# A change to a kernel

A Trainium2 kernel in raw Bass. Each change is traced through the code before it is run; then its result is given, and at the end why.

## The inputs

From the reference program:

~~~python
kernel_name = 'mk_conv_preact_d1_conv_nchw256_r2_ec796a'
_drawn_inputs = setup_inputs
def setup_inputs(seed: int=0):
    np.random.seed(seed)
    _w = jnp.asarray
    def _rec_inputs():
        import jax
        import jax.numpy as jnp
        _gk = jax.random.key(seed)
        x = -0.0002928 + 1 * jax.random.normal(jax.random.fold_in(_gk, 1), (4, 128, 32, 32), jnp.float32)
        return x
    x = _rec_inputs()
    def _L0_conv_setup():
        import jax, jax.numpy as jnp
        import numpy as np
        THRESHOLD = 10.0
        K = 24
        EPS = 1e-09
        BN_EPS = 1e-05
        key = jax.random.key(seed)
        k0, k1, k2, k3 = jax.random.split(key, 4)
        B, C, H, W = (4, 128, 32, 32)
        x = jax.random.normal(k0, (B, C, H, W), jnp.float32)
        fc_w = jax.random.normal(k1, (C, C), jnp.float32) * (1.0 / np.sqrt(C))
        fc_b = jax.random.normal(k2, (C,), jnp.float32) * 0.01
        dist_w = jax.random.normal(k3, (32, C), jnp.float32) * (1.0 / np.sqrt(C))
        bn_gamma = jnp.ones((C,), jnp.float32)
        bn_beta = jnp.zeros((C,), jnp.float32)
        return {'x': x, 'fc_w': fc_w, 'fc_b': fc_b, 'dist_w': dist_w, 'bn_gamma': bn_gamma, 'bn_beta': bn_beta}
    _L0_conv_all = _L0_conv_setup()
    _L0_conv_in = {k: v for k, v in _L0_conv_all.items() if k in ('fc_w', 'fc_b', 'dist_w', 'bn_gamma', 'bn_beta')}
    del _L0_conv_all
    return {'x': x, 'L0_conv_fc_w': _L0_conv_in['fc_w'], 'L0_conv_fc_b': _L0_conv_in['fc_b'], 'L0_conv_dist_w': _L0_conv_in['dist_w'], 'L0_conv_bn_gamma': _L0_conv_in['bn_gamma'], 'L0_conv_bn_beta': _L0_conv_in['bn_beta']}
def setup_inputs(seed=0):
    import zlib
    import numpy as np
    out = dict(_drawn_inputs(seed))
    spreads = {'L0_conv_bn_gamma': (1.0, 0.2), 'L0_conv_bn_beta': (0.0, 0.1)}
    factors = {}
    for name, (base, spread) in spreads.items():
        noise = np.random.default_rng([zlib.crc32(name.encode()), seed]).standard_normal(out[name].shape)
        drawn = base * np.exp(spread * noise) if base else spread * noise
        out[name] = jnp.asarray(drawn.astype(out[name].dtype))
    for name, factor in factors.items():
        out[name] = (out[name] * factor).astype(out[name].dtype)
    return out
~~~

## The kernel

This version passes the check below. Parts that the changes do not touch are left out, as marked.

~~~python
from contextlib import ExitStack
import concourse.bass as bass
from concourse import mybir
from concourse.alu_op_type import AluOpType as ALU
import numpy as np
ACT = mybir.ActivationFunctionType
AX = mybir.AxisListType
F32 = mybir.dt.float32
BF16 = mybir.dt.bfloat16
F32R = mybir.dt.float32r
I32 = mybir.dt.int32
P = 128
B, C, N, E = 4, 128, 1024, 32
TILES = N // P
ALL = B * TILES
HALF = N // 2
TH = TILES // 2
PIECES = 3
T_PIECES = 2
NEAREST = 24
CHUNK = 64
CHUNKS = N // CHUNK
GROUP = 4
GN_EPS, BN_EPS, DEG_EPS = 1e-5, 1e-5, 1e-9
assert GN_EPS == BN_EPS
KEYS = 8
HS = TILES
THRS = 4
FLAGS = 4
XBUFS = 3
AHEAD = 4
SCALE_STEP = 3
EMB_STEPS = {0: 1, 5: 2, 10: 3}
X_MIDDLE = {1: (0, 1), 4: (1, 0), 5: (1, 1), 10: (2, 0), 12: (2, 1), 20: (3, 0), 21: (3, 1)}
X_LOW = {2: (0, 1), 4: (1, 0), 5: (1, 1), 11: (2, 0), 13: (2, 1), 20: (3, 0), 21: (3, 1)}
WIDEN_STEPS = {6: (0, 1), 7: (2, 3), 8: (4, 5), 10: (6,), 11: (7,)}
X_STEPS = {3: [(1, 0)], 4: [(1, 1)], 8: [(2, 0)], 9: [(2, 1)], 18: [(3, 0), (3, 1)]}
T_BLOCKS = HALF // (C + 1)
T_BANKS = -(-TILES // T_BLOCKS)
ROWS = E + 2
SECOND = P // 2
LAST_IN = -float(np.nextafter(np.float32(100), np.float32(200))) / 2
FIRST_OUT = -float(np.nextafter(np.float32(-2 * LAST_IN), np.float32(200))) / 2
UNDER = 2 * P - 0.5
UNDER_LAST = P - 0.5
UNDER_BITS = int(np.float32(UNDER).view(np.int32))
UNDER_LAST_BITS = int(np.float32(UNDER_LAST).view(np.int32))
STEEP = 2.0 ** 80
KEY_SCALE = float(np.nextafter(np.float32(1), np.float32(0))) * STEEP
SELF_NOISE = 2.0 ** -11
SELF_MOST = 49.0
LOWEST = -3.0e38
HIGHEST = -1.0e-20
C_GROUP, C_IDENT, C_SQ, C_LR = 0, P, 2 * P, 3 * P
C_ONE = C_LR + 4
C_END = C_ONE + 1
def constants():
    c = np.zeros((P, C_END), np.float32)
    c[:, C_GROUP:C_GROUP + P] = np.kron(np.eye(P // GROUP), np.full((GROUP, GROUP), 1.0 / GROUP))
    c[:, C_IDENT:C_IDENT + P] = np.eye(P)
    c[:, C_ONE] = 1.0
    for row in (0, SECOND):
        for copy in (0, SECOND):
            c[row:row + E, C_SQ + copy + E:C_SQ + copy + E + 2] = -0.5
        c[row:row + E, C_LR] = c[row:row + E, C_LR + 2] = 1.0
        c[row + E, C_LR + 1] = c[row + E + 1, C_LR] = 1.0
        c[row + E, C_LR + 2] = c[row + E + 1, C_LR + 3] = 1.0
    return c
def halves():
    return [(h, slice(h * HALF, (h + 1) * HALF)) for h in range(2)]
def build(nc, x, fc_wT, fc_b, dist_wide, gamma, beta, const, norm_rows, inv_rows, out):
    ctx = ExitStack()
    with ctx:
        def sb(name, shape, dt=F32):
            return ctx.enter_context(nc.sbuf_tensor(name, shape, dt))
        def ps(name, shape, dt=F32):
            return ctx.enter_context(nc.psum_tensor(name, shape, dt))
        def sem(name):
            return ctx.enter_context(nc.semaphore(name))
# ... lines 80 to 82 left out
        cst = sb("cst", [P, C_END])
# ... lines 84 to 86 left out
        bias = sb("bias", [P, 1])
# ... lines 88 to 96 left out
        minus_half = sb("minus_half", [P, 2])
        warm = sb("warm", [P, 1])
        filler = sb("filler", [P, HALF], BF16)
        esq = sb("esq", [P, HALF])
        left = sb("left", [P, 2, N])
        right = sb("right", [P, 2, HALF])
        nsq = sb("nsq", [P, B, TILES])
# ... lines 104 to 108 left out
        key = sb("key", [P, KEYS, N])
# ... lines 110 to 118 left out
        H = sb("H", [P, HS, N], BF16)
        HT = sb("HT", [P, TILES, TILES, P], BF16)
# ... lines 121 to 132 left out
        pg = ps("pg", [P, 2, HALF])
        pt = ps("pt", [P, T_BANKS, HALF])
        po = ps("po", [P, 2, HALF])
        misc = ps("misc", [P, HALF])
        names = ("const_in d_in w_in x_in0 x_in1 x_in23 out_done setup ones_cols gstat gmean gdm gvar gsd gscale "
                 "xn0_ready xn_ready filled drained po_filled po_drained e_sq n_filled l_made r_made norm_out "
                 "x_hi x_res x_mid "
                 "x_lo limited signed marked flagged flag_read noise_made key_used h_ready h_used t_scaled t_hi "
                 "t_lo widened widened_last gvar_in bn_var rdv_ready rdv_out dvb_in spread dvb_made o_ready o_used y_ready step slow_step stats_done bn_sd "
                 "bn_affine silu_done summed filler_set").split()
        s = {n: sem("s_" + n) for n in names}
        norm_in = [sem(f"s_norm_in{b}") for b in range(B)]
        ht_in = [sem(f"s_ht_in{t}") for t in range(TILES)]
        def x_cols(b, t, q, wide=C):
            at = q * C + (q > 0)
            return xp[:, b % XBUFS, t, at:at + wide]
        T_GROUPS = [[(0, 3), (3, 1)], [(4, 2), (6, 2)]]
        def flag_at(g):
            row = g % FLAGS * (P // FLAGS)
            return misc[row:row + 1, 0:1]
        def least_at(g):
            row = g % FLAGS * (P // FLAGS)
            return least[row:row + 1, 0:1]
        g_sums = [misc, misc, pt[:, 0, :]]
        block = ctx.enter_context(nc.Block())
        first_pairs = [("key", 0, t) for t in range(AHEAD)]
        def pairs_of_step(b, t):
            got = []
            k = b * TILES + t + AHEAD
            if k < ALL:
                got.append(("key", k // TILES, k % TILES))
            if (B - 1, 0) in X_STEPS.get(b * TILES + t, []):
                got.append(("x", B - 1, 0))
            return got
        pair = {f: p for p, f in enumerate(first_pairs + [f for b in range(B) for t in range(TILES)
                                                           for f in pairs_of_step(b, t)])}
        po_pair = {("emb", 0): 0, ("x", 0): 1, ("emb", 1): 2, ("x", 1): 3, ("emb", 2): 4, ("x", 2): 5, ("emb", 3): 6}
        def x_bank(b, h):
            return (po if ("x", b) in po_pair else pg)[:, h, :]
        GATHER = {(b, t): (b - 1, n) for b in range(1, B)
                  for t, n in ((4, 8), (5, 8), (6, 8), (7, 8))[:3 if b == B - 1 else 4]}
        GATHER.update({(B - 1, 4): (B - 2, 12), (B - 1, 5): (B - 2, 12)})
        GROUPS = [(a, a + 1) for a in range(0, ALL - 6, 2)] + [(a,) for a in range(ALL - 6, ALL)]
        LEAD = {g[0]: i for i, g in enumerate(GROUPS)}
        TAIL_OF = {g[-1]: i for i, g in enumerate(GROUPS)}
        RELEASE = {k: [] for k in range(ALL + 1)}
# ... lines 179 to 181 left out
        SCATTER = {k: [] for k in range(ALL)}
# ... lines 183 to 188 left out
        WIDEN = {k: [] for k in range(ALL)}
# ... lines 190 to 194 left out
        def parts(b):
            return [(0, HALF), (HALF, 3 * HALF // 2), (3 * HALF // 2, N)] if b == B - 1 else [(0, HALF), (HALF, N)]
        def out_bank(b, i):
            a, z = parts(b)[i]
            return (pt if b == B - 1 else po)[:, i, 0:z - a]
        SILUS = [(b, a, z) for b in range(B) for a, z in ([(0, HALF), (HALF, N)] if b == 0 else
                                                          parts(b) if b == B - 1 else [(0, N)])]
        SUMS = [(b, a, z) for b in range(B) for a, z in parts(b)]
        def silus_before(b, z):
            return 1 + [sb == b and sa < z <= sz for sb, sa, sz in SILUS].index(True)
        @block.sync
        def _(sp):
            sp.dma_start(x_sb[:, 0, 0:HALF], x[0, :, 0:HALF]).then_inc(s["x_in0"], 16)
            sp.dma_start(cst[:, :], const).then_inc(s["const_in"], 16)
            sp.wait_ge(s["x_in0"], 32)
            sp.dma_start(x_sb[:, 1, :], x[1]).then_inc(s["x_in1"], 16)
            sp.dma_start(x_sb[:, 2:B, :], x[2:B].rearrange("b c n -> c b n")).then_inc(s["x_in23"], 16)
            def norms_out(b):
                sp.wait_ge(s["r_made"], b + 1)
                sp.dma_start(norm_rows[b, :].rearrange("(h n) -> h n", h=2),
                             right[E:SECOND + E + 1:SECOND, b % 2, :]).then_inc(s["norm_out"], 16)
            def norms_in(b):
                sp.wait_ge(s["norm_out"], 16 * (b + 1))
                sp.dma_start(nsq[:, b, :], norm_rows[b, :].rearrange("(t p) -> p t", p=P),
                             allow_slow_non_contiguous=True).then_inc(norm_in[b], 16)
            def inverse_out(b):
                sp.wait_ge(s["rdv_ready"], b + 1)
                sp.dma_start(inv_rows[b, :].rearrange("(t p) -> p t", p=P), rdv[:, b, :],
                             allow_slow_non_contiguous=True).then_inc(s["rdv_out"], 16)
            def inverse_in(b):
                if b > 1:
                    sp.wait_ge(s["o_used"], 2 * (b - 1))
                sp.wait_ge(s["rdv_out"], 16 * (b + 1))
                sp.dma_start(dvb[:, b % 2, :], inv_rows[b:b + 1, :].to_broadcast([P, N])).then_inc(s["dvb_in"], 16)
            def transpose(b, t):
                k = b * TILES + t
                if b > 0:
                    sp.wait_ge(s["widened"], k - TILES + 1)
                sp.wait_ge(s["h_ready"], k + 1)
                sp.dma_start_transpose(HT[:, t, :, :], H[:, k % HS, :]).then_inc(ht_in[t], 16)
            norms_out(0)
            norms_in(0)
            norms_out(1)
            norms_in(1)
            for b in range(B):
                for t in range(TILES):
                    transpose(b, t)
                    if b > 0 and t == 0:
                        inverse_in(b - 1)
                    for step, image in EMB_STEPS.items():
                        if image > 1 and b * TILES + t == step - 1:
                            norms_out(image)
                        if image > 1 and b * TILES + t == step:
                            norms_in(image)
                    if t == TILES - 1 and b < B - 1:
                        inverse_out(b)
            for i, (b, a, z) in enumerate(SUMS):
                sp.wait_ge(s["summed"], i + 1)
                sp.dma_start(out[b, :, a:z], y[:, b, a:z]).then_inc(s["out_done"], 16)
            sp.wait_ge(s["out_done"], 16 * len(SUMS))
        @block.tensor
        def _(pe):
            ident = cst[:, C_IDENT:C_IDENT + P]
            group = cst[:, C_GROUP:C_GROUP + P]
            sqsum = cst[:, C_SQ:C_SQ + P]
            def group_means(k, a, z):
                pe.wait_ge(s["gstat"], k + 1)
                pe.matmul(g_sums[k][:, 0:z - a], group, gn_mv[:, a:z, 0], start=True, stop=True).then_inc(s["gmean"], 1)
            def group_variances(k, a, z):
                pe.wait_ge(s["gdm"], k + 1)
                pe.matmul(g_sums[k][:, B:B + z - a], group, gn_q[:, a:z], start=True, stop=True).then_inc(s["gvar"], 1)
            def bank_free(p, h):
                if p > 0:
                    pe.wait_ge(s["drained"], 2 * (p - 1) + h + 1)
            def po_free(item, h):
                if po_pair[item] > 0:
                    pe.wait_ge(s["po_drained"], 2 * (po_pair[item] - 1) + h + 1)
            def embed(b):
                pe.wait_ge(s["d_in"], 16)
                if b > 0:
                    pe.wait_ge(s["xn_ready"], b)
                else:
                    pe.wait_ge(s["xn0_ready"], 2)
                for h in range(2):
                    po_free(("emb", b), h)
                    for row, half in ((0, h), (SECOND, 1 - h)):
                        rows = slice(row, row + SECOND)
                        mm = pe.matmul(po[rows, h, :], dW[:, rows], xn[:, b, half * HALF:(half + 1) * HALF], start=True,
                                       stop=False, skip_group_check=True)
                    mm.then_inc(s["po_filled"], 1)
            def norms(b):
                pe.wait_ge(s["e_sq"], b + 1)
                for h in range(2):
                    for row, half in ((0, h), (SECOND, 1 - h)):
                        rows = slice(row, row + SECOND)
                        src = slice(half * SECOND, half * SECOND + E)
                        mm = pe.matmul(po[rows, h, :], sqsum[src, rows], esq[src, :], start=False, stop=True,
                                       skip_group_check=True)
                    mm.then_inc(s["n_filled"], 1)
            def fill_x(b, h):
                if b == 0:
                    pe.wait_ge(s["w_in"], 16 * 4)
                if ("x", b) in po_pair:
                    po_free(("x", b), h)
                else:
                    bank_free(pair["x", b, 0], h)
                for i in range(TH):
                    n = h * HALF + i * P
                    mm = pe.matmul(x_bank(b, h)[:, i * C:(i + 1) * C], xn[:, b, n:n + P], wT[:, :], start=True, stop=True,
                                   skip_group_check=True)
                mm.then_inc(s["po_filled" if ("x", b) in po_pair else "filled"], 1)
            def fill_key(b, t):
                p = pair["key", b, t]
                if t == 0:
                    pe.wait_ge(s["r_made"], b + 1)
                    pe.wait_ge(s["l_made"], 2 * b + 2)
                for h in range(2):
                    bank_free(p, h)
                    rows = slice(h * SECOND, (h + 1) * SECOND)
                    at = (t * P + h * HALF) % N
                    pe.matmul(pg[:, h, :], left[rows, b % 2, at:at + P], right[rows, b % 2, :],
                              start=True, stop=True).then_inc(s["filled"], 1)
            def flag(k):
                pe.wait_ge(s["marked"], k + 1)
                if k in LEAD and LEAD[k] >= FLAGS:
                    pe.wait_ge(s["flag_read"], LEAD[k] - FLAGS + 1)
                g = LEAD[k] if k in LEAD else LEAD[k - 1]
                pe.matmul(flag_at(g), marks[:, k % THRS:k % THRS + 1], one_b[:, :], start=k in LEAD,
                          stop=k in TAIL_OF, skip_group_check=True).then_inc(s["flagged"], 1)
            def scatter(k):
                b, t = divmod(k, TILES)
                if t == 0:
                    pe.wait_ge(s["x_lo"], 2 * (b + 1))
                    if b == 0:
                        pe.wait_ge(s["ones_cols"], 1)
                        pe.wait_ge(s["gvar_in"], 1)
                    if b > 0:
                        pe.wait_ge(s["t_scaled"], 2 * b)
                pe.wait_ge(s["h_ready"], k + 1)
                for j in range(TILES):
                    lhs = H[:, k % HS, j * P:(j + 1) * P]
                    at = j % T_BLOCKS * (C + 1)
                    for q in range(PIECES):
                        wide = C + 1 if q == 0 else C
                        mm = pe.matmul(pt[:, j // T_BLOCKS, at:at + wide], lhs, x_cols(b, t, q, wide),
                                       start=(t == 0 and j % T_BLOCKS == 0 and q == 0),
                                       stop=(t == TILES - 1 and q == PIECES - 1), skip_group_check=True)
                mm.then_inc(s["h_used"], 1)
            gathered = [0] * B
            def gather(b, n):
                for i in range(gathered[b], gathered[b] + n):
# ... lines 346 to 357 left out
                    if part == 0 and j % TH == 0:
                        pe.wait_ge(s[("t_hi", "t_lo")[q]], 2 * b + j // TH + 1)
                    mm = pe.matmul(out_bank(b, part), tp[:, q, j * C:(j + 1) * C], wide[:, h, j, a - h * HALF:z - h * HALF],
                                   start=(j == 0 and q == 0), stop=(j == TILES - 1 and q == T_PIECES - 1),
                                   skip_group_check=True)
                    if q == T_PIECES - 1 and j == TILES - 1:
                        mm.then_inc(s["o_ready"], 1)
                gathered[b] += n
            def spread_inverse(b):
                pe.wait_ge(s["rdv_ready"], b + 1)
                for h in range(2):
                    pe.wait_ge(s["drained"], 2 * (len(pair) - 1) + h + 1)
                    for i in range(TH):
                        t = h * TH + i
                        mm = pe.matmul(pg[:, h, i * P:(i + 1) * P], rdv[:, b, t:t + 1].to_broadcast([P, P]), ident,
                                       start=True, stop=True, skip_group_check=True)
                    mm.then_inc(s["spread"], 1)
            def keep_busy(n):
                for i in range(n):
                    pe.matmul(pt[:, 1, :], filler[:, 0:P], filler[:, :], start=True, stop=True,
                              skip_group_check=True)
# ... lines 379 to 383 left out
            group_variances(0, 0, 1)
            keep_busy(4)
            embed(0)
            norms(0)
            group_means(1, 1, 2)
            keep_busy(3)
            fill_key(0, 0)
# ... lines 391 to 398 left out
            for b in range(B):
                for t in range(TILES):
                    k = b * TILES + t
                    if k + AHEAD < ALL:
                        fill_key((k + AHEAD) // TILES, (k + AHEAD) % TILES)
                    early = k >= ALL - 3
                    if early:
                        flag(k - 1)
                    for kk in SCATTER[k]:
                        scatter(kk)
                    if k in EMB_STEPS:
                        embed(EMB_STEPS[k])
                    if k - 1 in EMB_STEPS:
                        norms(EMB_STEPS[k - 1])
                    for bb, h in X_STEPS.get(k, []):
                        fill_x(bb, h)
                    if k == 1:
# ... lines 416 to 429 left out
        def _(act):
            act.dma_start(x_sb[:, 0, HALF:N], x[0, :, HALF:N]).then_inc(s["x_in0"], 16)
            act.dma_start(dW[:, :], dist_wide).then_inc(s["d_in"], 16)
            act.dma_start(wT[:, :], fc_wT).then_inc(s["w_in"], 16)
            act.dma_start(bias[:, :], fc_b).then_inc(s["w_in"], 16)
            act.dma_start(gb[:, 0:1], gamma).then_inc(s["w_in"], 16)
            act.dma_start(gb[:, 1:2], beta).then_inc(s["w_in"], 16)
            act.wait_ge(s["setup"], 1)
            act.activation(warm[:, :], eps_col[:, :], ACT.Sqrt)
            def group_sd(k, a, z):
                act.wait_ge(s["gvar"], k + 1)
                act.activation(gn_sd[:, a:z], g_sums[k][:, B:B + z - a], ACT.Sqrt, bias=eps_col[:, :]).then_inc(s["gsd"], 1)
            def squares(b):
                act.wait_ge(s["po_filled"], 2 * po_pair["emb", b] + 1)
                act.activation(esq[:, :], po[:, 0, :], ACT.Square).then_inc(s["e_sq"], 1)
            def copy_left(b, h):
                act.wait_ge(s["n_filled"], 2 * b + h + 1)
                act.activation(left[:, b % 2, h * HALF:(h + 1) * HALF], po[:, h, :], ACT.Identity,
                               scale=cst[:, C_LR:C_LR + 1], bias=cst[:, C_LR + 1:C_LR + 2]).then_inc(s["l_made"], 1)
            def copy_right(b):
                if b > 1:
                    act.wait_ge(s["norm_out"], 16 * (b - 1))
                act.activation(right[:, b % 2, :], po[:, 0, :], ACT.Identity, scale=cst[:, C_LR + 2:C_LR + 3],
                               bias=cst[:, C_LR + 3:C_LR + 4]).then_inc(s["r_made"], 1)
            def operands(b, h):
                copy_left(b, h)
                if h == 0:
                    copy_right(b)
                    act.wait_ge(s["r_made"], b + 1)
                act.wait_ge(s["l_made"], 2 * b + h + 1)
                act.sem_inc(s["po_drained"], 1)
            def first_operands():
                copy_left(0, 1)
                act.wait_ge(s["r_made"], 1)
                copy_left(0, 0)
                act.wait_ge(s["l_made"], 2)
                for h in range(2):
                    act.sem_inc(s["po_drained"], 1)
            def drain_x(b, h):
                cols = slice(h * HALF, (h + 1) * HALF)
                if ("x", b) in po_pair:
                    act.wait_ge(s["po_filled"], 2 * po_pair["x", b] + h + 1)
                else:
                    act.wait_ge(s["filled"], 2 * pair["x", b, 0] + h + 1)
                if b > 0:
                    act.wait_ge(s["x_lo"], 2 * (b - 1) + h + 1)
                if b >= XBUFS:
                    act.wait_ge(s["h_used"], TILES * (b - XBUFS + 1))
                act.activation(x32[:, cols], x_bank(b, h), ACT.Copy).then_inc(s["x_hi"], 1)
                act.wait_ge(s["x_hi"], 4 * b + 2 * h + 1)
                act.sem_inc(s["po_drained" if ("x", b) in po_pair else "drained"], 1)
                act.activation(x_cols(b, slice(h * TH, (h + 1) * TH), 0),
                               x32[:, cols].rearrange("p (t c) -> p t c", c=C), ACT.Copy).then_inc(s["x_hi"], 1)
            def drain_key(b, t):
                p = pair["key", b, t]
                k = b * TILES + t
                for h, cols in halves():
                    act.wait_ge(s["filled"], 2 * p + h + 1)
                    if h == 0 and k >= KEYS:
                        act.wait_ge(s["key_used"], k - KEYS + 1)
                    act.activation(key[:, k % KEYS, cols], pg[:, h, :], ACT.Copy).then_inc(s["drained"], 1)
            def adjacency(k):
                b, t = divmod(k, TILES)
                act.wait_ge(s["limited"], k + 1)
                if k >= HS:
                    act.wait_ge(s["h_used"], k - HS + 1)
                    act.wait_ge(ht_in[k % HS], 16 * (k // HS))
                act.activation(H[:, k % HS, :], key[:, k % KEYS, :], ACT.Sigmoid, scale=KEY_SCALE,
                               bias=bound[:, k % THRS:k % THRS + 1], accum_out=cs[:, b, t:t + 1]).then_inc(s["signed"], 1)
            def mark(k):
                b, t = divmod(k, TILES)
                act.wait_ge(s["signed"], k + 1)
                if k == 0:
                    act.wait_ge(s["setup"], 5)
                if k >= THRS:
                    act.wait_ge(s["flagged"], k - THRS + 1)
                act.activation(marks[:, k % THRS:k % THRS + 1], cs[:, b, t:t + 1], ACT.Sigmoid, scale=-STEEP,
                               bias=most[:, :]).then_inc(s["marked"], 1)
            def t_high(b):
                if b > 0:
                    act.wait_ge(s["o_ready"], 2 * b)
                for h, cols in halves():
                    act.wait_ge(s["t_scaled"], 2 * b + h + 1)
                    act.activation(tp[:, 0, cols], t32[:, cols], ACT.Copy).then_inc(s["t_hi"], 1)
            def widen_last():
                act.wait_ge(ht_in[TILES - 1], 16 * B)
                act.activation(wide[:, 1, TH:TILES, HALF - P:HALF], HT[:, TILES - 1, TH:TILES, :], ACT.Copy)\
                    .then_inc(s["widened_last"], 1)
            def spread_copy(b):
                for h, cols in halves():
                    act.wait_ge(s["spread"], h + 1)
                    act.activation(dvb[:, b % 2, cols], pg[:, h, :], ACT.Copy).then_inc(s["dvb_made"], 1)
            group_sd(0, 0, 1)
            squares(0)
            first_operands()
            drain_key(0, 0)
            group_sd(1, 1, 2)
# ... lines 527 to 532 left out
            for b in range(B):
                for t in range(TILES):
# ... lines 535 to 540 left out
                        t_high(b - 1)
                    if k + AHEAD < ALL:
                        drain_key((k + AHEAD) // TILES, (k + AHEAD) % TILES)
                    if k > 0:
                        mark(k - 1)
                    if k in EMB_STEPS:
                        squares(EMB_STEPS[k])
                    if k - 1 in EMB_STEPS:
                        operands(EMB_STEPS[k - 1], 0)
                    for bb, h in X_STEPS.get(k, []):
                        drain_x(bb, h)
            adjacency(ALL - 1)
            mark(ALL - 1)
# ... lines 554 to 558 left out
            for b, a, z in SILUS:
                act.activation(y[:, b, a:z], y[:, b, a:z], ACT.Silu, scale=bn_s[:, 2:3],
                               bias=bn_s[:, 3:4]).then_inc(s["silu_done"], 1)
        @block.gpsimd
        def _(pool):
# ... lines 564 to 569 left out
            def normalise(b):
                pool.tensor_scalar(xn[:, b, :], x_sb[:, b, :], gn_nm[:, b:b + 1], gn_rs[:, b:b + 1],
                                   ALU.add, ALU.mult).then_inc(s["xn_ready"], 1)
            def x_tiles(a, h):
                return a[:, h * HALF:(h + 1) * HALF].rearrange("p (t c) -> p t c", c=C)
            def x_piece(b, h, q):
                return x_cols(b, slice(h * TH, (h + 1) * TH), q)
            def x_middle(b, h):
                pool.wait_ge(s["x_hi"], 4 * b + 2 * h + 2)
                pool.tensor_tensor(x_tiles(xr32, h), x_tiles(x32, h), x_piece(b, h, 0), ALU.subtract)\
                    .then_inc(s["x_res"], 1)
                pool.wait_ge(s["x_res"], 2 * b + h + 1)
                pool.tensor_copy(x_piece(b, h, 1), x_tiles(xr32, h)).then_inc(s["x_mid"], 1)
            def x_low(b, h):
                pool.wait_ge(s["x_mid"], 2 * b + h + 1)
                pool.tensor_tensor(x_piece(b, h, 2), x_tiles(xr32, h), x_piece(b, h, 1), ALU.subtract)\
                    .then_inc(s["x_lo"], 1)
            def t_low(b):
                for h, cols in halves():
                    pool.wait_ge(s["t_hi"], 2 * b + h + 1)
                    pool.tensor_tensor(tp[:, 1, cols], t32[:, cols], tp[:, 0, cols].bitcast(F32), ALU.subtract)\
                        .then_inc(s["t_lo"], 1)
            def widen(k):
                b, t = divmod(k, TILES)
                pool.wait_ge(ht_in[t], 16 * (b + 1))
                if b > 0 and t % TH == 0:
                    pool.wait_ge(s["o_ready"], 2 * (b - 1) + t // TH + 1)
                pool.tensor_copy(wide[:, t // TH, :, t % TH * P:(t % TH + 1) * P], HT[:, t, :, :]).then_inc(s["widened"], 1)
            def widen_last():
                pool.wait_ge(ht_in[TILES - 1], 16 * B)
                pool.tensor_copy(wide[:, 1, 0:TH, HALF - P:HALF], HT[:, TILES - 1, 0:TH, :]).then_inc(s["widened_last"], 1)
            def residual(b, h):
                pool.wait_ge(s["o_used"], 2 * b + h + 1)
                pool.tensor_tensor(y[:, b, h * HALF:(h + 1) * HALF], prod[:, h, :], xn[:, b, h * HALF:(h + 1) * HALF],
                                   ALU.add).then_inc(s["y_ready"], 1)
            def group_inverse():
                pool.wait_ge(s["gvar_in"], 1)
                pool.wait_ge(s["setup"], 2)
                pool.tensor_tensor(gn_rs[:, 2:B], gn_sd[:, 2:B], minus_half[:, :], ALU.pow).then_inc(s["gscale"], 1)
            def self_noise(b):
                pool.wait_ge(norm_in[b], 16)
                if b > 0:
                    pool.wait_ge(s["noise_made"], 3 * b)
                pool.tensor_scalar(vast[:, :], nsq[:, b, :], -SELF_MOST / SELF_NOISE, LOWEST, ALU.is_lt, ALU.mult)\
                    .then_inc(s["noise_made"], 1)
                pool.tensor_scalar(noise[:, b, :], nsq[:, b, :], SELF_NOISE, HIGHEST, ALU.mult, ALU.min)\
                    .then_inc(s["noise_made"], 1)
                pool.wait_ge(s["noise_made"], 3 * b + 2)
                pool.tensor_tensor(noise[:, b, :], noise[:, b, :], vast[:, :], ALU.add).then_inc(s["noise_made"], 1)
            self_noise(0)
            pool.wait_ge(s["gscale"], 2)
# ... lines 621 to 624 left out
            pool.wait_ge(s["const_in"], 16)
            pool.tensor_copy(ident_b[:, :], cst[:, C_IDENT:C_IDENT + P]).then_inc(s["setup"], 1)
            for b in range(B):
                for t in range(TILES):
# ... lines 629 to 655 left out
        def _(dve):
            chain = [0]
            def signal(ins):
                chain[0] += 1
                ins.then_inc(s["step"], 1)
                return chain[0]
            def link(ins):
                dve.wait_ge(s["step"], signal(ins))
            def group_stats(a, z):
                for b in range(a, z):
                    for h in range(2):
                        ins = dve.bn_stats(gn_stats[:, b, h, :], x_sb[:, b, h * HALF:(h + 1) * HALF])
                return signal(ins)
            def group_moments(a, z):
                for b in range(a, z):
                    ins = dve.bn_aggr(gn_mv[:, b, :], gn_stats[:, b, :, :])
                ins.then_inc(s["gstat"], 1)
            def group_scale(k, a, z):
                dve.wait_ge(s["gmean"], k + 1)
                moved = signal(dve.tensor_tensor(gn_dm[:, a:z], gn_mv[:, a:z, 0], g_sums[k][:, 0:z - a], ALU.subtract))
                signal(dve.tensor_scalar(gn_nm[:, a:z], g_sums[k][:, 0:z - a], -1.0, None, ALU.mult))
                dve.wait_ge(s["step"], moved)
                for b in range(a, z):
                    ins = dve.scalar_tensor_tensor(gn_q[:, b:b + 1], gn_dm[:, b:b + 1], gn_dm[:, b:b + 1],
                                                   gn_mv[:, b:b + 1, 1], ALU.mult, ALU.add)
                ins.then_inc(s["gdm"], 1)
            def group_inverse(k, a, z):
                dve.wait_ge(s["gsd"], k + 1)
                dve.reciprocal(gn_rs[:, a:z], gn_sd[:, a:z]).then_inc(s["gscale"], 1)
# ... lines 685 to 694 left out
                def ahead(first, end):
                    if k + 1 < ALL:
                        candidates(k + 1, range(first, end))
# ... lines 698 to 716 left out
            def limit(k):
                b, t = divmod(k, TILES)
                if t == 0:
                    dve.wait_ge(s["noise_made"], 3 * (b + 1))
                if k >= THRS:
                    dve.wait_ge(s["signed"], k - THRS + 1)
                dve.tensor_scalar(bound[:, k % THRS:k % THRS + 1], top[:, k % THRS, 2, 7:8], noise[:, b, t:t + 1], -STEEP,
                                  ALU.min, ALU.mult).then_inc(s["limited"], 1)
            def read_flag(g):
                i = LEAD[g[0]]
                dve.wait_ge(s["flagged"], g[-1] + 1)
                dve.tensor_copy(least_at(i), flag_at(i)).then_inc(s["flag_read"], 1)
# ... lines 729 to 743 left out
                def then(ins):
                    steps[0] += 1
                    ins.then_inc(s["slow_step"], 1)
                    dve.wait_ge(s["slow_step"], steps[0])
# ... lines 748 to 777 left out
            def split_last_t(b):
                for h, cols in halves():
                    dve.wait_ge(s["t_hi"], 2 * b + h + 1)
                    dve.tensor_tensor(tp[:, 1, cols], t32[:, cols], tp[:, 0, cols].bitcast(F32), ALU.subtract)\
                        .then_inc(s["t_lo"], 1)
            def invert_dv(b):
                link(dve.tensor_scalar(rdv[:, b, :], cs[:, b, :], DEG_EPS, None, ALU.max))
                dve.reciprocal(rdv[:, b, :], rdv[:, b, :]).then_inc(s["rdv_ready"], 1)
# ... lines 786 to 797 left out
            def y_stats(b, h):
                dve.wait_ge(s["y_ready"], 2 * b + h + 1)
                return dve.bn_stats(bn_st[:, 2 * b + h, :], y[:, b, h * HALF:(h + 1) * HALF])
            dve.memset(xp[:, :, :, C:C + 1], 1.0).then_inc(s["ones_cols"], 1)
            dve.wait_ge(s["x_in0"], 32)
            dve.wait_ge(s["step"], group_stats(0, 1))
            group_moments(0, 1)
            group_scale(0, 0, 1)
            group_inverse(0, 0, 1)
            dve.wait_ge(s["gscale"], 1)
            for h, cols in halves():
                dve.tensor_scalar(xn[:, 0, cols], x_sb[:, 0, cols], gn_nm[:, 0:1], gn_rs[:, 0:1], ALU.add, ALU.mult)\
                    .then_inc(s["xn0_ready"], 1)
            dve.wait_ge(s["x_in1"], 16)
            dve.wait_ge(s["step"], group_stats(1, 2))
            group_moments(1, 2)
            dve.wait_ge(s["n_filled"], 1)
            dve.tensor_scalar(right[:, 0, :], po[:, 0, :], cst[:, C_LR + 2:C_LR + 3], cst[:, C_LR + 3:C_LR + 4],
                              ALU.mult, ALU.add).then_inc(s["r_made"], 1)
            group_scale(1, 1, 2)
            dve.wait_ge(s["x_in23"], 16)
            group_stats(2, 3)
            group_inverse(1, 1, 2)
            candidates(0, range(CHUNKS))
            dve.wait_ge(s["step"], group_stats(3, B))
            group_moments(2, B)
            for b in range(B):
                for t in range(TILES):
# ... lines 826 to 829 left out
                    if k == 2:
                        dve.wait_ge(s["gvar"], 3)
                        dve.tensor_scalar(gn_sd[:, 2:B], g_sums[2][:, B:B + 2], GN_EPS, None, ALU.add).then_inc(s["gvar_in"], 1)
                    for g in RELEASE[k]:
                        release(g)
# ... lines 835 to 862 left out
            dve.wait_ge(s["stats_done"], 1)
            dve.tensor_scalar(bn_s[:, 0:1], bn_mv[:, 1:2], BN_EPS, None, ALU.add).then_inc(s["bn_var"], 1)
            link(dve.tensor_tensor(centre[:, 0:1], bn_mv[:, 0:1], bias[:, :], ALU.add))
            link(dve.tensor_tensor(centre[:, 1:2], bias[:, :], centre[:, 0:1], ALU.subtract))
            link(dve.tensor_tensor(centre[:, 0:1], centre[:, 1:2], gb[:, 0:1], ALU.mult))
            dve.wait_ge(s["bn_sd"], 1)
            dve.tensor_tensor(bn_s[:, 2:3], bn_s[:, 1:2], gb[:, 0:1], ALU.mult).then_inc(s["bn_affine"], 1)
            dve.scalar_tensor_tensor(bn_s[:, 3:4], centre[:, 0:1], bn_s[:, 1:2], gb[:, 1:2], ALU.mult, ALU.add)\
                .then_inc(s["bn_affine"], 1)
            for b, a, z in SUMS:
                dve.wait_ge(s["silu_done"], silus_before(b, z))
                dve.tensor_tensor(y[:, b, a:z], y[:, b, a:z], x_sb[:, b, a:z], ALU.add).then_inc(s["summed"], 1)
def kernel(x, L0_conv_fc_w, L0_conv_fc_b, L0_conv_dist_w, L0_conv_bn_gamma, L0_conv_bn_beta):
    import concourse.bacc as bacc
    from concourse.bass_utils import run_bass_kernel_spmd
    dist_wide = np.zeros((C, P), np.float32)
    dist_wide[:, 0:E] = np.transpose(L0_conv_dist_w)
    dist_wide[:, SECOND:SECOND + E] = np.transpose(L0_conv_dist_w)
    arrays = {
        "x": np.ascontiguousarray(x).reshape(B, C, N),
        "fc_wT": np.ascontiguousarray(np.transpose(L0_conv_fc_w)),
# ... lines 884 to 890 left out
    args = [nc.dram_tensor(k, a.shape, mybir.dt.from_np(a.dtype), kind="ExternalInput").ap()
            for k, a in arrays.items()]
    out = nc.dram_tensor("out", (B, C, N), F32, kind="ExternalOutput").ap()
    norm_rows = nc.dram_tensor("norm_rows", (B, N), F32, kind="Internal").ap()
    inv_rows = nc.dram_tensor("inv_rows", (B, N), F32, kind="Internal").ap()
    build(nc, *args, norm_rows, inv_rows, out)
    r = run_bass_kernel_spmd(nc, [arrays], core_ids=[0])
    return r.results[0]["out"].reshape(B, C, 32, 32)
~~~

## The check

Each version is built for the chip and then run in the instruction-level simulator with its race detector on. The run must end, and the outputs must be finite and agree with the reference within bounds. A version can fail by a data race, a semaphore race, a deadlock, NaN or inf, wrong values, a read of memory that it has not written, or a refusal by the build. The simulator fills memory that was never written with NaN and refuses most reads of bytes that still belong to an earlier tile.

## Change 1, to the kernel above

~~~diff
--- before.py
+++ after.py
@@ -37,7 +37,6 @@
 X_STEPS = {3: [(1, 0)], 4: [(1, 1)], 8: [(2, 0)], 9: [(2, 1)], 18: [(3, 0), (3, 1)]}
 T_BLOCKS = HALF // (C + 1)
 T_BANKS = -(-TILES // T_BLOCKS)
-ROWS = E + 2
 SECOND = P // 2
 LAST_IN = -float(np.nextafter(np.float32(100), np.float32(200))) / 2
 FIRST_OUT = -float(np.nextafter(np.float32(-2 * LAST_IN), np.float32(200))) / 2
@@ -51,24 +50,19 @@
 SELF_MOST = 49.0
 LOWEST = -3.0e38
 HIGHEST = -1.0e-20
-C_GROUP, C_IDENT, C_SQ, C_LR = 0, P, 2 * P, 3 * P
-C_ONE = C_LR + 4
-C_END = C_ONE + 1
+C_GROUP, C_IDENT, C_LR = 0, P, 2 * P
+C_END = C_LR + 2
 def constants():
     c = np.zeros((P, C_END), np.float32)
     c[:, C_GROUP:C_GROUP + P] = np.kron(np.eye(P // GROUP), np.full((GROUP, GROUP), 1.0 / GROUP))
     c[:, C_IDENT:C_IDENT + P] = np.eye(P)
-    c[:, C_ONE] = 1.0
     for row in (0, SECOND):
-        for copy in (0, SECOND):
-            c[row:row + E, C_SQ + copy + E:C_SQ + copy + E + 2] = -0.5
-        c[row:row + E, C_LR] = c[row:row + E, C_LR + 2] = 1.0
-        c[row + E, C_LR + 1] = c[row + E + 1, C_LR] = 1.0
-        c[row + E, C_LR + 2] = c[row + E + 1, C_LR + 3] = 1.0
+        c[row:row + E, C_LR] = 1.0
+        c[row + E:row + 2 * E, C_LR + 1] = -0.5
     return c
 def halves():
     return [(h, slice(h * HALF, (h + 1) * HALF)) for h in range(2)]
-def build(nc, x, fc_wT, fc_b, dist_wide, gamma, beta, const, norm_rows, inv_rows, out):
+def build(nc, x, fc_wT, fc_b, dist_wide, gamma, beta, const, inv_rows, out):
     ctx = ExitStack()
     with ctx:
         def sb(name, shape, dt=F32):
@@ -97,7 +91,6 @@
         minus_half = sb("minus_half", [P, 2])
         warm = sb("warm", [P, 1])
         filler = sb("filler", [P, HALF], BF16)
-        esq = sb("esq", [P, HALF])
         left = sb("left", [P, 2, N])
         right = sb("right", [P, 2, HALF])
         nsq = sb("nsq", [P, B, TILES])
@@ -135,13 +128,12 @@
         po = ps("po", [P, 2, HALF])
         misc = ps("misc", [P, HALF])
         names = ("const_in d_in w_in x_in0 x_in1 x_in23 out_done setup ones_cols gstat gmean gdm gvar gsd gscale "
-                 "xn0_ready xn_ready filled drained po_filled po_drained e_sq n_filled l_made r_made norm_out "
+                 "xn0_ready xn_ready filled drained po_filled po_drained l_made r_made norms_summed norms_made "
                  "x_hi x_res x_mid "
                  "x_lo limited signed marked flagged flag_read noise_made key_used h_ready h_used t_scaled t_hi "
                  "t_lo widened widened_last gvar_in bn_var rdv_ready rdv_out dvb_in spread dvb_made o_ready o_used y_ready step slow_step stats_done bn_sd "
                  "bn_affine silu_done summed filler_set").split()
         s = {n: sem("s_" + n) for n in names}
-        norm_in = [sem(f"s_norm_in{b}") for b in range(B)]
         ht_in = [sem(f"s_ht_in{t}") for t in range(TILES)]
         def x_cols(b, t, q, wide=C):
             at = q * C + (q > 0)
@@ -153,6 +145,11 @@
         def least_at(g):
             row = g % FLAGS * (P // FLAGS)
             return least[row:row + 1, 0:1]
+        def norms_at(b):
+            at = 2 * TILES + b % 2 * TILES
+            return misc[:, at:at + TILES]
+        def rights(b):
+            return 4 + 3 * b
         g_sums = [misc, misc, pt[:, 0, :]]
         block = ctx.enter_context(nc.Block())
         first_pairs = [("key", 0, t) for t in range(AHEAD)]
@@ -209,14 +206,6 @@
             sp.wait_ge(s["x_in0"], 32)
             sp.dma_start(x_sb[:, 1, :], x[1]).then_inc(s["x_in1"], 16)
             sp.dma_start(x_sb[:, 2:B, :], x[2:B].rearrange("b c n -> c b n")).then_inc(s["x_in23"], 16)
-            def norms_out(b):
-                sp.wait_ge(s["r_made"], b + 1)
-                sp.dma_start(norm_rows[b, :].rearrange("(h n) -> h n", h=2),
-                             right[E:SECOND + E + 1:SECOND, b % 2, :]).then_inc(s["norm_out"], 16)
-            def norms_in(b):
-                sp.wait_ge(s["norm_out"], 16 * (b + 1))
-                sp.dma_start(nsq[:, b, :], norm_rows[b, :].rearrange("(t p) -> p t", p=P),
-                             allow_slow_non_contiguous=True).then_inc(norm_in[b], 16)
             def inverse_out(b):
                 sp.wait_ge(s["rdv_ready"], b + 1)
                 sp.dma_start(inv_rows[b, :].rearrange("(t p) -> p t", p=P), rdv[:, b, :],
@@ -232,20 +221,11 @@
                     sp.wait_ge(s["widened"], k - TILES + 1)
                 sp.wait_ge(s["h_ready"], k + 1)
                 sp.dma_start_transpose(HT[:, t, :, :], H[:, k % HS, :]).then_inc(ht_in[t], 16)
-            norms_out(0)
-            norms_in(0)
-            norms_out(1)
-            norms_in(1)
             for b in range(B):
                 for t in range(TILES):
                     transpose(b, t)
                     if b > 0 and t == 0:
                         inverse_in(b - 1)
-                    for step, image in EMB_STEPS.items():
-                        if image > 1 and b * TILES + t == step - 1:
-                            norms_out(image)
-                        if image > 1 and b * TILES + t == step:
-                            norms_in(image)
                     if t == TILES - 1 and b < B - 1:
                         inverse_out(b)
             for i, (b, a, z) in enumerate(SUMS):
@@ -256,7 +236,6 @@
         def _(pe):
             ident = cst[:, C_IDENT:C_IDENT + P]
             group = cst[:, C_GROUP:C_GROUP + P]
-            sqsum = cst[:, C_SQ:C_SQ + P]
             def group_means(k, a, z):
                 pe.wait_ge(s["gstat"], k + 1)
                 pe.matmul(g_sums[k][:, 0:z - a], group, gn_mv[:, a:z, 0], start=True, stop=True).then_inc(s["gmean"], 1)
@@ -282,15 +261,15 @@
                         mm = pe.matmul(po[rows, h, :], dW[:, rows], xn[:, b, half * HALF:(half + 1) * HALF], start=True,
                                        stop=False, skip_group_check=True)
                     mm.then_inc(s["po_filled"], 1)
-            def norms(b):
-                pe.wait_ge(s["e_sq"], b + 1)
-                for h in range(2):
-                    for row, half in ((0, h), (SECOND, 1 - h)):
-                        rows = slice(row, row + SECOND)
-                        src = slice(half * SECOND, half * SECOND + E)
-                        mm = pe.matmul(po[rows, h, :], sqsum[src, rows], esq[src, :], start=False, stop=True,
-                                       skip_group_check=True)
-                    mm.then_inc(s["n_filled"], 1)
+            def row_norms(b):
+                pe.wait_ge(s["r_made"], rights(b))
+                if b > 1:
+                    pe.wait_ge(s["norms_made"], b - 1)
+                for t in range(TILES):
+                    rows = slice(t // TH * SECOND + E, t // TH * SECOND + 2 * E)
+                    mm = pe.matmul(norms_at(b)[:, t:t + 1], right[rows, b % 2, t % TH * P:(t % TH + 1) * P],
+                                   cst[rows, C_LR + 1:C_LR + 2], start=True, stop=True, skip_group_check=True)
+                mm.then_inc(s["norms_summed"], 1)
             def fill_x(b, h):
                 if b == 0:
                     pe.wait_ge(s["w_in"], 16 * 4)
@@ -306,7 +285,7 @@
             def fill_key(b, t):
                 p = pair["key", b, t]
                 if t == 0:
-                    pe.wait_ge(s["r_made"], b + 1)
+                    pe.wait_ge(s["r_made"], rights(b))
                     pe.wait_ge(s["l_made"], 2 * b + 2)
                 for h in range(2):
                     bank_free(p, h)
@@ -384,7 +363,7 @@
             group_variances(0, 0, 1)
             keep_busy(4)
             embed(0)
-            norms(0)
+            row_norms(0)
             group_means(1, 1, 2)
             keep_busy(3)
             fill_key(0, 0)
@@ -409,7 +388,7 @@
                     if k in EMB_STEPS:
                         embed(EMB_STEPS[k])
                     if k - 1 in EMB_STEPS:
-                        norms(EMB_STEPS[k - 1])
+                        row_norms(EMB_STEPS[k - 1])
                     for bb, h in X_STEPS.get(k, []):
                         fill_x(bb, h)
                     if k == 1:
@@ -439,29 +418,37 @@
             def group_sd(k, a, z):
                 act.wait_ge(s["gvar"], k + 1)
                 act.activation(gn_sd[:, a:z], g_sums[k][:, B:B + z - a], ACT.Sqrt, bias=eps_col[:, :]).then_inc(s["gsd"], 1)
-            def squares(b):
-                act.wait_ge(s["po_filled"], 2 * po_pair["emb", b] + 1)
-                act.activation(esq[:, :], po[:, 0, :], ACT.Square).then_inc(s["e_sq"], 1)
             def copy_left(b, h):
-                act.wait_ge(s["n_filled"], 2 * b + h + 1)
+                act.wait_ge(s["po_filled"], 2 * po_pair["emb", b] + h + 1)
+                if b > 1:
+                    act.wait_ge(s["filled"], 2 * pair["key", b - 2, TILES - 1] + 2)
                 act.activation(left[:, b % 2, h * HALF:(h + 1) * HALF], po[:, h, :], ACT.Identity,
                                scale=cst[:, C_LR:C_LR + 1], bias=cst[:, C_LR + 1:C_LR + 2]).then_inc(s["l_made"], 1)
-            def copy_right(b):
+            def squares(b):
+                for row in (E, SECOND + E):
+                    act.activation(right[row:row + E, b % 2, :], po[row:row + E, 0, :], ACT.Square).then_inc(s["r_made"], 1)
+            def make_right(b):
+                act.wait_ge(s["po_filled"], 2 * po_pair["emb", b] + 1)
                 if b > 1:
-                    act.wait_ge(s["norm_out"], 16 * (b - 1))
-                act.activation(right[:, b % 2, :], po[:, 0, :], ACT.Identity, scale=cst[:, C_LR + 2:C_LR + 3],
-                               bias=cst[:, C_LR + 3:C_LR + 4]).then_inc(s["r_made"], 1)
+                    act.wait_ge(s["filled"], 2 * pair["key", b - 2, TILES - 1] + 2)
+                act.activation(right[:, b % 2, :], po[:, 0, :], ACT.Copy).then_inc(s["r_made"], 1)
+                act.wait_ge(s["r_made"], rights(b) - 2)
+                squares(b)
             def operands(b, h):
                 copy_left(b, h)
                 if h == 0:
-                    copy_right(b)
-                    act.wait_ge(s["r_made"], b + 1)
+                    act.wait_ge(s["r_made"], rights(b))
                 act.wait_ge(s["l_made"], 2 * b + h + 1)
                 act.sem_inc(s["po_drained"], 1)
+            def copy_norms(b):
+                act.wait_ge(s["norms_summed"], b + 1)
+                act.activation(nsq[:, b, :], norms_at(b), ACT.Copy).then_inc(s["norms_made"], 1)
             def first_operands():
-                copy_left(0, 1)
-                act.wait_ge(s["r_made"], 1)
+                act.wait_ge(s["po_filled"], 1)
+                squares(0)
                 copy_left(0, 0)
+                copy_norms(0)
+                act.wait_ge(s["r_made"], 4)
                 act.wait_ge(s["l_made"], 2)
                 for h in range(2):
                     act.sem_inc(s["po_drained"], 1)
@@ -487,7 +474,10 @@
                     act.wait_ge(s["filled"], 2 * p + h + 1)
                     if h == 0 and k >= KEYS:
                         act.wait_ge(s["key_used"], k - KEYS + 1)
-                    act.activation(key[:, k % KEYS, cols], pg[:, h, :], ACT.Copy).then_inc(s["drained"], 1)
+                    if h == 0 and t == 0:
+                        act.wait_ge(s["norms_made"], b + 1)
+                    act.activation(key[:, k % KEYS, cols], pg[:, h, :], ACT.Identity, bias=nsq[:, b, t:t + 1])\
+                        .then_inc(s["drained"], 1)
             def adjacency(k):
                 b, t = divmod(k, TILES)
                 act.wait_ge(s["limited"], k + 1)
@@ -520,7 +510,6 @@
                     act.wait_ge(s["spread"], h + 1)
                     act.activation(dvb[:, b % 2, cols], pg[:, h, :], ACT.Copy).then_inc(s["dvb_made"], 1)
             group_sd(0, 0, 1)
-            squares(0)
             first_operands()
             drain_key(0, 0)
             group_sd(1, 1, 2)
@@ -544,9 +533,11 @@
                     if k > 0:
                         mark(k - 1)
                     if k in EMB_STEPS:
-                        squares(EMB_STEPS[k])
+                        make_right(EMB_STEPS[k])
                     if k - 1 in EMB_STEPS:
                         operands(EMB_STEPS[k - 1], 0)
+                    if k - 2 in EMB_STEPS:
+                        copy_norms(EMB_STEPS[k - 2])
                     for bb, h in X_STEPS.get(k, []):
                         drain_x(bb, h)
             adjacency(ALL - 1)
@@ -607,7 +598,7 @@
                 pool.wait_ge(s["setup"], 2)
                 pool.tensor_tensor(gn_rs[:, 2:B], gn_sd[:, 2:B], minus_half[:, :], ALU.pow).then_inc(s["gscale"], 1)
             def self_noise(b):
-                pool.wait_ge(norm_in[b], 16)
+                pool.wait_ge(s["norms_made"], b + 1)
                 if b > 0:
                     pool.wait_ge(s["noise_made"], 3 * b)
                 pool.tensor_scalar(vast[:, :], nsq[:, b, :], -SELF_MOST / SELF_NOISE, LOWEST, ALU.is_lt, ALU.mult)\
@@ -811,9 +802,12 @@
             dve.wait_ge(s["x_in1"], 16)
             dve.wait_ge(s["step"], group_stats(1, 2))
             group_moments(1, 2)
-            dve.wait_ge(s["n_filled"], 1)
-            dve.tensor_scalar(right[:, 0, :], po[:, 0, :], cst[:, C_LR + 2:C_LR + 3], cst[:, C_LR + 3:C_LR + 4],
-                              ALU.mult, ALU.add).then_inc(s["r_made"], 1)
+            dve.wait_ge(s["po_filled"], 1)
+            for row in (0, SECOND):
+                dve.tensor_copy(right[row:row + E, 0, :], po[row:row + E, 0, :]).then_inc(s["r_made"], 1)
+            dve.wait_ge(s["po_filled"], 2)
+            dve.tensor_scalar(left[:, 0, HALF:N], po[:, 1, :], cst[:, C_LR:C_LR + 1], cst[:, C_LR + 1:C_LR + 2],
+                              ALU.mult, ALU.add).then_inc(s["l_made"], 1)
             group_scale(1, 1, 2)
             dve.wait_ge(s["x_in23"], 16)
             group_stats(2, 3)
@@ -876,8 +870,8 @@
     import concourse.bacc as bacc
     from concourse.bass_utils import run_bass_kernel_spmd
     dist_wide = np.zeros((C, P), np.float32)
-    dist_wide[:, 0:E] = np.transpose(L0_conv_dist_w)
-    dist_wide[:, SECOND:SECOND + E] = np.transpose(L0_conv_dist_w)
+    for row in range(0, P, E):
+        dist_wide[:, row:row + E] = np.transpose(L0_conv_dist_w)
     arrays = {
         "x": np.ascontiguousarray(x).reshape(B, C, N),
         "fc_wT": np.ascontiguousarray(np.transpose(L0_conv_fc_w)),
@@ -891,8 +885,7 @@
     args = [nc.dram_tensor(k, a.shape, mybir.dt.from_np(a.dtype), kind="ExternalInput").ap()
             for k, a in arrays.items()]
     out = nc.dram_tensor("out", (B, C, N), F32, kind="ExternalOutput").ap()
-    norm_rows = nc.dram_tensor("norm_rows", (B, N), F32, kind="Internal").ap()
     inv_rows = nc.dram_tensor("inv_rows", (B, N), F32, kind="Internal").ap()
-    build(nc, *args, norm_rows, inv_rows, out)
+    build(nc, *args, inv_rows, out)
     r = run_bass_kernel_spmd(nc, [arrays], core_ids=[0])
     return r.results[0]["out"].reshape(B, C, 32, 32)
~~~

### Trace

1. The hunks, in order.
   - Constants: `ROWS`, `C_SQ`, `C_ONE` go. `C_LR` shrinks to two columns, a scale and a bias.
   - `build` loses `norm_rows`; `esq` is dropped.
   - Semaphores: `e_sq`, `n_filled`, `norm_out`, `norm_in` go; `norms_summed`, `norms_made` arrive.
   - `norms_at(b)` is `misc[:, 16:24]` or `misc[:, 24:32]`; `rights(b)` is 4, 7, 10, 13.
   - SP loses the norm DMAs.
   - PE: `norms` becomes `row_norms`, writing `misc`.
   - ACT: `squares`, `make_right` and `copy_left` read `po`; `copy_norms` reads `misc` into `nsq`; `drain_key` adds the bias `nsq`.
   - Pool waits on `norms_made`.
   - DVE writes `right[...,0,:]` in two pieces and `left[:, 0, HALF:N]`.
   - The host makes four copies of the distance weights.

2. Arithmetic. With four copies, `po` rows 0..31 and 32..63 both hold e for half h, and rows 64..127 hold the other half. `left` becomes [e; -0.5], since rows E..2E have scale 0 and bias -0.5. `right` becomes [e; e*e]. A K=64 product gives e_i.e_j - 0.5|e_j|^2, and the bias `nsq` adds -0.5|e_i|^2. For h=1, t=0: `at` = 512, rows 64..127 of `left` at 512 hold half 0, as needed. `row_norms` takes t=4 from rows 96..127, half 1. The values agree with the old key.

3. Counts of `r_made`. Image 0: two from `squares(0)`, two from DVE, so 4. Image 1: the Copy makes 5, `rights(1) - 2` = 5, squares make 7. Image 3: 11, then 13. Waits are always for the full sum of both engines, and only ACT adds after 4. `l_made`: ACT one and DVE one for image 0, waited at 2; image 1 at 3 and 4. No wait is met by a wrong increment.

4. Does startup deadlock? PE `embed(0)` raises `po_filled`. ACT squares; DVE, after `group_moments(1, 2)`, copies; `r_made` reaches 4; `row_norms(0)` runs; ACT `copy_norms(0)` passes; PE goes on to `group_means(1, 1, 2)`; DVE `group_scale(1, 1, 2)` has its `gmean`. DVE needs nothing from `copy_norms` before that. Closed. In the loop, `make_right(1)` is at k=0, `row_norms(1)` at k=1, `copy_norms(1)` at k=2, and `drain_key(1, 0)` at k=4. For image 3 these are 10, 11, 12 and 20. No cycle shows.

5. Reuse of `left` and `right`. Image 2 writes slot 0 after `filled >= 2 * pair["key", 0, 7] + 2`, the last matmul reading image 0. `row_norms(0)` precedes those in PE order, and matmuls complete in order. Closed by that wait. `nsq` is written by ACT, and Pool reads after `norms_made`; `drain_key` waits for it at t == 0. The constants: the DVE no longer waits on `n_filled`, but `po_filled` comes from PE after group matmuls that read `cst`; their `const_in` wait is in lines left out.

6. `po` bank 0 at start. ACT's `squares(0)` reads partitions 32..63 and 96..127, DVE's `tensor_copy` reads 0..31 and 64..95: different quadrants. Then ACT runs `copy_left(0, 0)` on all of `po[:, 0, :]`. Does anything hold it behind the DVE copies? The old order had `act.wait_ge(s["r_made"], 1)` before it. Now `copy_left` waits only for `po_filled` 1, the same value the DVE waits for; `r_made` 4 is waited afterwards. So ACT and DVE may read bank 0, quadrants 0 and 2, at once. The Trainium skill's page PSUM — Partial Sum Buffer says two engines in one bank and quadrant collide, reads against reads included. DVE's read of `po[:, 1, :]` is a different bank.

7. `misc` at start. PE issues `row_norms(0)`, whose last matmul raises `norms_summed`, and next
   `pe.matmul(g_sums[k][:, 0:z - a], group, gn_mv[:, a:z, 0], ...)` with k=1, into `misc[:, 0:1]`, all 128 partitions. Its wait `gstat >= 2` is already met: DVE issued `group_moments(1, 2)` before the copies that raised `r_made`. Meanwhile ACT runs `act.activation(nsq[:, b, :], norms_at(b), ACT.Copy)` on `misc[:, 16:24]`, all partitions. Is there a wait on `norms_made` in `group_means`? None; `row_norms` has one only for b > 1. Nothing orders the PE write and the ACT read in one bank and quadrant. Bytes differ, but the same skill page puts the hazard by bank and quadrant, not by address. DVE's `group_scale(1, 1, 2)` also reads `misc` after `gmean`, unordered with `copy_norms(0)`.

8. Were the old accesses of `misc` ordered? `gdm` follows DVE's reads before `group_variances`. `flag_at` spaces flags 32 partitions apart, so PE writes one quadrant while DVE reads another, and quadrant reuse waits on `flag_read`. The new norms cover all four quadrants. At k=11 `row_norms(3)` waits on `r_made` 13 and `norms_made` 2, not on `flag_read`, so DVE's `tensor_copy(least_at(i), flag_at(i))` can coincide with it. The same holds for `copy_norms` on ACT against `flag` on PE.

9. Written bits. Each `row_norms` matmul has `start=True` and clears bits across `misc`. A pair such as (4, 5) accumulates between `flag(4)` and `flag(5)`. If `row_norms(2)` falls between them, `flag(5)` overwrites and the sum is about 128, under `UNDER` = 255.5. The ordinary flag placement is left out, and what the low sum triggers is partly left out, so no finding rests here.

10. Row tiles. In `row_norms`, t=3 uses contraction rows 32..63 and t=4 rows 96..127, both writing all quadrants of `misc`, one column each, back to back. The skill's page warns that different row tiles may not write one bank at once. Old `norms` sent its row tiles to separate output halves. This is another possible conflict.

11. Other operands. Starts at partitions 32 and 96 suit ACT and the PE row groups. The open `po` group (`stop=False`) was read mid-group before by `squares`, and the page allows a synchronised read. `nsq[:, b, t:t + 1]` is a legal [P, 1] bias.

12. Weighing. Values, counts and waits hold. The unordered bank accesses do not: first `po` bank 0 between `copy_left(0, 0)` and the DVE copies, then, nearly bound to overlap, `misc` between `group_means(1, 1, 2)` and `copy_norms(0)`, and later norms against flags. The forecast is a PSUM bank conflict; the remaining doubt is whether the check counts distinct bytes of one bank.

Verdict before the run: it fails with a data race (chance of passing: 27 in 100).

### Result

The version failed with a data race.

~~~text
PsumBankConflict: PSUM bank conflict (core 0): DVE READ(po) and the earlier Activation READ(po) both use PSUM bank 5, partitions 0-31, and nothing orders them: the earlier instruction is Activation instruction #11 and engine DVE is only synchronized with Activation instructions through #8.
Prior Instruction I-1564 : ACT Activation wait:S[s_po_filled]>=1 out=[dt.float32@left_set:[[2048, 128], [1, 512]]] in=[dt.float32@po_set:[[1024, 128], [1, 512]], dt.float32@cst_set+257:[[258, 128], [1, 1]], dt.float32@cst_set+256:[[258, 128], [1, 1]], 0] func=ActivationFunctionType.Identity  update:S[s_l_made]++1
Current Instruction I-2282 : DVE TensorCopy wait:S[s_po_filled]>=1 out=[dt.float32@right_set:[[1024, 32], [1, 512]]] in=[dt.float32@po_set:[[1024, 32], [1, 512]]]  update:S[s_r_made]++1
~~~

## Trying a fix

Step 6 found the reported race. `copy_left(0, 0)`, ACT #11, and the DVE copy of rows 0 to 31 wait only for `po_filled` 1; DVE knows ACT through #8. Steps 7, 8 and 10 name the same slip in `misc`, mended by giving the norms the drained `po` bank and one row tile.

~~~diff
--- before.py
+++ after.py
@@ -52,5 +52,5 @@
 HIGHEST = -1.0e-20
 C_GROUP, C_IDENT, C_LR = 0, P, 2 * P
-C_END = C_LR + 2
+C_END = C_LR + 4
 def constants():
     c = np.zeros((P, C_END), np.float32)
@@ -60,4 +60,5 @@
         c[row:row + E, C_LR] = 1.0
         c[row + E:row + 2 * E, C_LR + 1] = -0.5
+        c[row + E:row + 2 * E, C_LR + 2 + row // SECOND] = -0.5
     return c
 def halves():
@@ -146,7 +147,5 @@
             row = g % FLAGS * (P // FLAGS)
             return least[row:row + 1, 0:1]
-        def norms_at(b):
-            at = 2 * TILES + b % 2 * TILES
-            return misc[:, at:at + TILES]
+        row_sums = po[:, 0, 0:TILES]
         def rights(b):
             return 4 + 3 * b
@@ -260,14 +259,12 @@
                         rows = slice(row, row + SECOND)
                         mm = pe.matmul(po[rows, h, :], dW[:, rows], xn[:, b, half * HALF:(half + 1) * HALF], start=True,
-                                       stop=False, skip_group_check=True)
+                                       stop=True, skip_group_check=True)
                     mm.then_inc(s["po_filled"], 1)
             def row_norms(b):
                 pe.wait_ge(s["r_made"], rights(b))
-                if b > 1:
-                    pe.wait_ge(s["norms_made"], b - 1)
-                for t in range(TILES):
-                    rows = slice(t // TH * SECOND + E, t // TH * SECOND + 2 * E)
-                    mm = pe.matmul(norms_at(b)[:, t:t + 1], right[rows, b % 2, t % TH * P:(t % TH + 1) * P],
-                                   cst[rows, C_LR + 1:C_LR + 2], start=True, stop=True, skip_group_check=True)
+                pe.wait_ge(s["l_made"], 2 * b + 1 if b > 0 else 2)
+                for t in range(TH):
+                    mm = pe.matmul(row_sums[:, t:TILES:TH], right[:, b % 2, t * P:(t + 1) * P],
+                                   cst[:, C_LR + 2:C_LR + 4], start=True, stop=True, skip_group_check=True)
                 mm.then_inc(s["norms_summed"], 1)
             def fill_x(b, h):
@@ -440,15 +437,19 @@
                     act.wait_ge(s["r_made"], rights(b))
                 act.wait_ge(s["l_made"], 2 * b + h + 1)
+                if h == 0:
+                    copy_norms(b)
+                    act.wait_ge(s["norms_made"], b + 1)
                 act.sem_inc(s["po_drained"], 1)
             def copy_norms(b):
                 act.wait_ge(s["norms_summed"], b + 1)
-                act.activation(nsq[:, b, :], norms_at(b), ACT.Copy).then_inc(s["norms_made"], 1)
+                act.activation(nsq[:, b, :], row_sums, ACT.Copy).then_inc(s["norms_made"], 1)
             def first_operands():
                 act.wait_ge(s["po_filled"], 1)
                 squares(0)
+                act.wait_ge(s["r_made"], 4)
                 copy_left(0, 0)
+                act.wait_ge(s["l_made"], 2)
                 copy_norms(0)
-                act.wait_ge(s["r_made"], 4)
-                act.wait_ge(s["l_made"], 2)
+                act.wait_ge(s["norms_made"], 1)
                 for h in range(2):
                     act.sem_inc(s["po_drained"], 1)
@@ -537,6 +538,4 @@
                     if k - 1 in EMB_STEPS:
                         operands(EMB_STEPS[k - 1], 0)
-                    if k - 2 in EMB_STEPS:
-                        copy_norms(EMB_STEPS[k - 2])
                     for bb, h in X_STEPS.get(k, []):
                         drain_x(bb, h)
~~~

`r_made` 4 holds `copy_left(0, 0)` behind the DVE copies. `l_made` and `r_made` hold the norm matmuls behind every reader of `po` bank 0, and `norms_made` holds `po_drained` behind ACT's read of them. Masks keep the halves apart in one full-height product. PE now waits for ACT at steps 1, 6 and 11, where a cycle through left-out lines is the main risk. The left-out call of `operands` for h=1 likely follows. Chance of passing: 77 in 100.

The patched version passed the check.

The pass shows that the reported conflict is gone, by the wait for `r_made` 4 that now stands before `copy_left(0, 0)`. The diff, not the pass, shows that the norms stay off SP. The patch was not run on a chip. Step 10 is not the same slip as steps 7 and 8: it concerns two TensorE writes from different row tiles, not two engines. No run tests the `po` move, the masked constants or `stop=True` alone. The patch gives up `copy_norms` one step after `operands(b, 0)`, and `fill_x` into `po` bank 0 now waits for the norms' copy too. That `operands` for h=1 follows is a guess at left-out lines.

## Why change 1 failed

The deciding rule is on the Trainium skill's page PSUM — Partial Sum Buffer: two engines may not use one bank and quadrant at once, reads against reads included. The original kernel put `act.wait_ge(s["r_made"], 1)` before ACT's second read of that bank, behind the DVE's. By that page a chip run in which the two overlap raises `PSUM_COLLISION` and mostly returns wrong data. How often they would overlap was not measured.

The trace in hindsight. The forecast was right, and step 6 decided it.

The result settles that read against read is reported. It does not settle step 12's doubt about distinct bytes, since the reported reads share columns.

The `misc` conflicts of steps 7 and 8 never showed in a run. The patched version lacks them: the norms go to `po[:, 0, 0:TILES]`, between the last read of the embedding there and the release by `po_drained`. Step 10's row tiles, also never reported, are gone too, since each product takes all 128 rows. So is the case of step 9, as no norm matmul clears bits in `misc` any more.

Step 9, and the flag placement behind step 8, rested on left-out lines.

To carry over. For each PSUM bank and 32-partition quadrant that two of TensorE, ScalarE and VectorE use, check that a chain of semaphore waits orders their accesses, even when both only read and even when the bytes differ. A wait placed after an access does not hold that access back.
